# A change to a kernel

A Trainium2 kernel in Tile for eight cores. Each change is traced through the code before it is run; then its result is given, and at the end why.

## The inputs

From the reference program:

~~~python
kernel_name = 'mk_vit_tower_d1_tok_img256_2c0ea5'
~~~

The reference program's inputs, by name, type and shape, before any split over the cores:

~~~text
x: bfloat16 [4, 64, 512, 64]
L0_tok_W: bfloat16 [256, 1152]
L0_attn_W_qkv: bfloat16 [256, 768]
L0_attn_b_qkv: bfloat16 [768]
L0_attn_W_out: bfloat16 [256, 256]
L0_attn_b_out: bfloat16 [256]
L0_ffn_router_w: bfloat16 [8, 256]
L0_ffn_w1: bfloat16 [8, 256, 256]
L0_ffn_b1: bfloat16 [8, 256]
L0_ffn_w2: bfloat16 [8, 256, 256]
L0_ffn_b2: bfloat16 [8, 256]
~~~

## The kernel

This version passes the check below. Lines that stand in the diff are not repeated here, as marked.

~~~python
from contextlib import ExitStack
import ml_dtypes
import numpy as np
import concourse.bass as bass
import concourse.tile as tile
from concourse import mybir
from concourse.libnrt import PhysicalAddress, logical_to_physical_core_id
from concourse.replica_groups import get_dma_mask_from_physical
BF = mybir.dt.bfloat16
F32 = mybir.dt.float32
ACT = mybir.ActivationFunctionType
ALU = mybir.AluOpType
AX = mybir.AxisListType
PS = bass.MemoryType.PSUM
GROUPS = [list(range(8))]
ROWS = [
    (("R", 0), ("R", 8)), (("R", 2), ("R", 6)), (("R", 4), ("I", 4)), (("I", 2), ("I", 6)),
    (("R", 1), ("R", 7)), (("R", 3), ("R", 5)), (("I", 1), ("I", 7)), (("I", 3), ("I", 5)),
]
def _bf16(v):
    u = np.asarray(v, np.float32).view(np.uint32)
    r = (u + 0x7FFF + ((u >> 16) & 1)) & np.uint32(0xFFFF0000)
    return r.view(np.float32)
def _coef(kind, f, p):
    a = 2.0 * np.pi * ((f * p) % 16) / 16.0
    c = np.cos(a) if kind == "R" else -np.sin(a)
    return 0.0 if abs(c) < 1e-9 else c
def _dft_tables():
    scales = []
    for j in range(8):
        vals = sorted({abs(_coef(k, f, j)) for pr in ROWS for (k, f) in pr} - {0.0})
        s = np.linspace(1.0, 2.0, 20001)
        err = np.zeros_like(s)
        for v in vals:
            err = np.maximum(err, np.abs(_bf16((s * v).astype(np.float32)) / (s * v) - 1))
        scales.append(float(s[int(np.argmin(err))]))
    tab = np.zeros((8, 8, 2), np.float32)
    for j in range(8):
        for kt, pr in enumerate(ROWS):
            for h, (kind, f) in enumerate(pr):
                tab[j, kt, h] = _bf16(np.float32(scales[j] * _coef(kind, f, j)))
    return tab, scales
def _peer(arm, rank):
    node = arm.node_id_4
    logical = arm.logical - arm.logical % 8 + rank
    phys = logical_to_physical_core_id(logical, node, trn_type="TRN2")
    pa = PhysicalAddress.from_phys(phys, node_id=node)
    return pa, get_dma_mask_from_physical(arm.pa.phys, phys)
def _route(arm, src, dst):
    base, node = arm.logical - arm.logical % 8, arm.node_id_4
    a, b = (logical_to_physical_core_id(base + r, node, trn_type="TRN2") for r in (src, dst))
    return get_dma_mask_from_physical(a, b)
def input_shard_spec():
    return {"x": (("core_a", "core_b"), None, None, "hbm")}
def kernel(tc, ins, outs):
    nc = tc.nc
    x = ins["x"]
    out = outs[0]
    V, A, T, G, S = nc.vector, nc.scalar, nc.tensor, nc.gpsimd, nc.sync
    pid = nc.sync.partition_id()
    tab, scales = _dft_tables()
    cst = np.zeros((128, 128 + 64 + 64 + 4), np.float32)
    cst[:, 0:128] = np.eye(128)
    cst[:, 128:192] = np.concatenate([np.eye(64), np.eye(64)], 0)
    for j in range(8):
        for kt in range(8):
            col = 192 + (j // 2) * 16 + kt * 2 + j % 2
            sign = -1.0 if kt >= 4 and j % 2 else 1.0
            cst[0:64, col] = sign * tab[j, kt, 0]
            cst[64:128, col] = sign * tab[j, kt, 1]
    for p in range(36):
        cst[p, 256 + p % 4] = 1.0
    cst_d = nc.inline_tensor(cst.astype(ml_dtypes.bfloat16), name="dftconst")
    with ExitStack() as st:
        const = st.enter_context(tc.tile_pool(name="const", bufs=1))
        big = st.enter_context(tc.tile_pool(name="big", bufs=1))
        small = st.enter_context(tc.tile_pool(name="small", bufs=6))
        dram = st.enter_context(tc.tile_pool(name="dram", bufs=2, space=bass.MemoryType.DRAM))
        hA = big.tile([128, 16, 256], F32, name="hA")
        lnT = big.tile([128, 2, 2048], BF, name="lnT")
        q2T = big.tile([128, 2, 2048], BF, name="q2T")
        w1 = big.tile([128, 8, 2, 256], BF, name="w1")
        w2 = big.tile([128, 8, 2, 256], BF, name="w2")
        qp = st.enter_context(tc.tile_pool(name="qp", bufs=2))
        xst = ExitStack()
# ... lines 86 to 92 stand in the diff
        XR = [xp.tile([128, 8, 8, 32], BF, name=f"XR{c}") for c in range(4)]
        XA = xp.tile([128, 8, 32, 32], BF, name="XA")
        XB = xp.tile([128, 8, 32, 32], BF, name="XB")
        xr = x[0].rearrange("c (k q p) v -> q c k p v", k=32, q=2, p=8)
        Wqkv = const.tile([128, 2, 768], BF, name="Wqkv")
        Wo = const.tile([128, 2, 256], BF, name="Wo")
        for ch in range(4):
            ks = slice(8 * ch, 8 * ch + 8)
            S.dma_start(out=XR[ch][0:64], in_=xr[0, :, ks])
            A.dma_start(out=XR[ch][64:128], in_=xr[1, :, ks])
            if ch == 0:
# ... lines 104 to 131 stand in the diff
        scp = const.tile([128, 4], F32, name="scp")
        scm = const.tile([128, 4], F32, name="scm")
        for j in range(8):
            hs = slice(64 * (j % 2), 64 * (j % 2) + 64)
            G.memset(scp[hs, j // 2:j // 2 + 1], 1.0 / (4.0 * scales[j]))
            G.memset(scm[hs, j // 2:j // 2 + 1], -1.0 / (4.0 * scales[j]))
        WX = const.tile([128, 8, 256], BF, name="WX")
        Wqc = const.tile([128, 2, 256], BF, name="Wqc")
        WkA = const.tile([128, 2, 512], BF, name="WkA")
        bkv = const.tile([128, 512], BF, name="bkv")
        smT = const.tile([128, 38], BF, name="smT")
        b1f = const.tile([128, 16], F32, name="b1f")
        bq1 = const.tile([128, 2], F32, name="bq1")
        b2z = const.tile([128, 4, 256], BF, name="b2z")
        mskf = const.tile([128, 4], F32, name="mskf")
        kvr = const.tile([128, 516], F32, name="kvr")
        KVP = const.tile([128, 2, 258], F32, name="KVP")
        KVb = const.tile([128, 2, 256], BF, name="KVb")
        invn = const.tile([128, 16], F32, name="invn")
        def piece_even(ch, i):
            ks = slice(8 * ch, 8 * ch + 8)
            xq = XR[ch][:].rearrange("c k p v -> c p k v")
# ... lines 154 to 199 stand in the diff
                for par in range(2):
                    use = [kt for kt in range(4 * par, 4 * par + 4) if np.any(tab[2 * jp:2 * jp + 2, kt])]
                    for i, kt in enumerate(use):
                        T.matmul(pw[:, par, :], lhsT=M[:, 2 * kt:2 * kt + 2, :].rearrange("p q c -> p (q c)"),
                                 rhs=WT[:, kt, :], start=i == 0, stop=i == len(use) - 1)
                Es = prep.tile([128, 256], F32, name="Es", bufs=2)
# ... lines 206 to 263 stand in the diff
            ts = slice(512 * g, 512 * g + 512)
            q4 = []
            for c in range(2):
                pq = pqs[c]
                for h in range(2):
                    T.matmul(pq[:], lhsT=Wqc[:, h, 128 * c:128 * c + 128], rhs=lnT[:, h, ts],
                             start=h == 0, stop=h == 1)
                A.activation(q2T[:, c, ts], pq[:], ACT.Square, bias=bq1[:, c:c + 1], scale=1024.0)
                q4.append(qp.tile([128, 512], BF, name=f"q4{c}"))
                V.tensor_tensor(q4[c][:], q2T[:, c, ts], q2T[:, c, ts], ALU.mult)
            for tt in range(4):
                for c in range(2):
                    T.matmul(pn[:, tt:tt + 1], lhsT=q4[c][:, 128 * tt:128 * tt + 128],
                             rhs=ones[:, 0:1], start=c == 0, stop=c == 1)
            qs = small.tile([128, 4], F32, name="qs")
            V.tensor_scalar(qs[:], pn[:, 0:4], (1e-19 * 2.0 ** 20) ** 2, None, ALU.max)
            G.tensor_tensor(invn[:, 4 * g:4 * g + 4], qs[:], mhalf[:], ALU.pow)
# ... lines 281 to 287 stand in the diff
                for h in range(2):
                    T.transpose(PT[:, h, :], lnh[t][:, 128 * h:128 * h + 128], ident)
            def p_tok(t):
                j, o = t // 2, t % 2
                Xs = XA if o == 0 else XB
                for p in range(8):
                    T.matmul(PH[t % 3][:, 0:256], lhsT=Xs[:, p, 4 * j:4 * j + 4, :], rhs=WX[:, p, :],
                             start=p == 0, stop=p == 7)
            def p_keys(t):
                pk, ts = PK[t % 2], slice(128 * t, 128 * t + 128)
                T.matmul(pk[:, 0:512], lhsT=E0[:], rhs=bkv[:], start=True, stop=False)
                for h in range(2):
                    T.matmul(pk[:], lhsT=lnT[:, h, ts], rhs=WkA[:, h, :], start=False, stop=h == 1)
            def p_gram(t):
                for c in range(2):
# ... lines 303 to 309 stand in the diff
            def a_square(t):
                k2[t] = work.tile([128, 256], F32, name="k2")
                k2s[t] = small.tile([128, 1], F32, name="k2s")
                A.activation(k2[t][:], PK[t % 2][:, 0:256], ACT.Square, accum_out=k2s[t][:])
            def v_k2p(t):
                rk = small.tile([128, 1], F32, name="rk")
                V.tensor_scalar(k2s[t][:], k2s[t][:], 1e-7, None, ALU.add)
                V.reciprocal(rk[:], k2s[t][:])
                V.tensor_scalar(Zs[t % 4][:].rearrange("p (a f) -> p a f", a=4)[:, 0::3, :],
                                k2[t][:].rearrange("p (c f) -> p c f", c=2), rk[:], None, ALU.mult)
            def v_stats(t):
                st6 = small.tile([128, 6], F32, name="st6")
                V.bn_stats(st6[:], PH[t % 3][:, 0:256])
                mv[t] = small.tile([128, 2], F32, name="mv")
                V.bn_aggr(mv[t][:], st6[:])
            def v_vals(t):
                V.tensor_copy(Zs[t % 4][:, 128:384], PK[t % 2][:, 256:512])
            def v_h(t):
                V.tensor_tensor(hA[:, t, :], PH[t % 3][:, 0:256], boutb[:], ALU.add)
            def g_rstd(t):
                rstd[t] = small.tile([128, 1], F32, name="rstd")
                nmr[t] = small.tile([128, 1], F32, name="nmr")
                G.tensor_scalar(mv[t][:, 1:2], mv[t][:, 1:2], 1e-5, None, ALU.add)
                G.tensor_tensor(rstd[t][:], mv[t][:, 1:2], mhalf[:, 0:1], ALU.pow)
# ... lines 334 to 374 stand in the diff
                if c == 0:
                    A.activation(KVP[:, c, 0:256], psG[c][:, lo:lo + 256], ACT.Copy)
                else:
                    V.tensor_copy(KVP[:, c, 0:256], psG[c][:, lo:lo + 256])
                V.scalar_tensor_tensor(junk[:], psG[c][:, gr:gr + 128], 1.0, identf[:], ALU.mult, ALU.mult,
                                       accum_out=KVP[:, c, 256:257])
            G.memset(KVP[:, :, 257:258], 0.0)
            for arm in tc.SwitchCoreId([mybir.EngineType.Pool], n=256):
                pa, mask = _peer(arm, (arm.logical % 8) ^ 1)
                kcc.remote_dma(kvr[:], KVP[:].rearrange("p c f -> p (c f)"), remote_sem=kcc.sems[0],
                               pid=pa.pnc, routing_id=pa.rid, dma_engine_mask=mask)
                kcc.wait_inc(kcc.sems[0], bin(mask).count("1"), acquire=[kvr[:]])
            kvst.close()
            queries(0, [PH[0], PH[1]], PK[0])
            queries(1, [PH[2], PH[0]], PK[1])
            KVs = work.tile([128, 2, 258], F32, name="KVs", bufs=1)
            rn = small.tile([128, 2], F32, name="rn")
            kv2 = kvr[:].rearrange("p (c f) -> p c f", c=2)
            V.tensor_tensor(rn[:], KVP[:, :, 256], kv2[:, :, 256], ALU.add)
            V.tensor_scalar(rn[:], rn[:], 1e-24, None, ALU.max)
            G.tensor_tensor(rn[:], rn[:], mhalf[:, 0:2], ALU.pow)
            V.tensor_tensor(KVs[:, :, 0:256], KVP[:, :, 0:256], kv2[:, :, 0:256], ALU.add)
            for c in range(2):
                V.tensor_scalar(KVb[:, c, :], KVs[:, c, 0:256], rn[:, c:c + 1], 1.0 / 64.0, ALU.mult, ALU.mult)
# ... lines 399 to 411 stand in the diff
                G.memset(cw[:], 0.0)
# ... lines 413 to 437 stand in the diff
                        A.activation(l2[:], hA[:, 4 * g + tt, :], ACT.Identity, bias=s2[:, tt:tt + 1], scale=rs[:, tt:tt + 1])
                        for h in range(2):
# ... lines 440 to 448 stand in the diff
                    for h in range(2):
                        T.matmul(pL[:, tt, :], lhsT=xT[:, h, 128 * t:128 * t + 128], rhs=rw[:, h, :], start=h == 0, stop=h == 1)
                L = fp.tile([128, 4, 8], F32, name="L")
                V.tensor_copy(L[:], pL)
                sel, mx = [], []
                for i in range(2):
                    m = small.tile([128, 4], F32, name=f"m{i}")
                    V.tensor_reduce(m[:], L[:], AX.X, ALU.max)
                    eq = fp.tile([128, 4, 8], F32, name=f"eq{i}")
                    V.tensor_tensor(eq[:], L[:], m[:].unsqueeze(2).broadcast_to([128, 4, 8]), ALU.is_equal)
                    V.tensor_tensor(eq[:], eq[:], revi[:], ALU.mult)
                    r = small.tile([128, 4], F32, name=f"r{i}")
                    V.tensor_reduce(r[:], eq[:], AX.X, ALU.max)
                    V.tensor_tensor(eq[:], revi[:], r[:].unsqueeze(2).broadcast_to([128, 4, 8]), ALU.is_equal)
                    sel.append(eq)
                    mx.append(m)
                    if i == 0:
                        V.scalar_tensor_tensor(L[:], eq[:], -3.0e38, L[:], ALU.mult, ALU.add)
                gap = small.tile([128, 4], F32, name="gap")
                V.tensor_tensor(gap[:], mx[0][:], mx[1][:], ALU.subtract)
                th = small.tile([128, 4], F32, name="th")
                A.activation(th[:], gap[:], ACT.Tanh, scale=0.5)
                wt = [small.tile([128, 4], F32, name=f"wt{i}") for i in range(2)]
                V.tensor_scalar(wt[0][:], th[:], 0.5, 0.5, ALU.mult, ALU.add)
                V.tensor_scalar(wt[1][:], th[:], -0.5, 0.5, ALU.mult, ALU.add)
                for i in range(2):
                    V.tensor_tensor(sel[i][:], sel[i][:], wt[i][:].unsqueeze(2).broadcast_to([128, 4, 8]), ALU.mult)
                V.tensor_tensor(cw[:, 0:32].rearrange("p (e t) -> p t e", t=4), sel[0][:], sel[1][:], ALU.add)
                G.tensor_copy(cw[:, 32:36], s2[:])
                pc = PU[:, 0, 0, :]
                T.transpose(pc, cw[:], ident)
# ... lines 480 to 499 stand in the diff
                    rank = arm.logical % 8
                    if rank:
                        pa, mask = _peer(arm, 0)
                        occ.remote_dma(stg[:, rank, sl], stg[:, 0, sl], remote_sem=occ.sems[i],
                                       pid=pa.pnc, routing_id=pa.rid, dma_engine_mask=mask)
                    else:
# ... lines 506 to 552 stand in the diff
~~~

## The check

Each version is built for the chip and then run in the instruction-level simulator with its race detector on. The run must end, and the outputs must be finite and agree with the reference within bounds. A version can fail by a data race, a semaphore race, a deadlock, NaN or inf, wrong values, a read of memory that it has not written, or a refusal by the build. The simulator fills memory that was never written with NaN and refuses most reads of bytes that still belong to an earlier tile. Tile gives a tile its slot at its first write; tiles of one tag take their slots in the order in which the code first writes them, while other ready work may be reordered; a deadlock over slots is found when the kernel is built.

## Change 1, to the kernel above

~~~diff
--- before.py
+++ after.py
@@ -86,7 +86,7 @@
         xp = xst.enter_context(tc.tile_pool(name="xp", bufs=1))
         work = xst.enter_context(tc.tile_pool(name="work", bufs=3))
         cb = const.tile([128, 260], BF, name="cb")
-        A.dma_start(out=cb[:], in_=cst_d[:, :])
+        S.dma_start(out=cb[:], in_=cst_d[:, :])
         ident = cb[:, 0:128]
         Wn = const.tile([128, 2, 1152], BF, name="Wn")
         S.dma_start(out=Wn[:], in_=ins["L0_tok_W"][:, :].rearrange("(h p) f -> p h f", p=128))
@@ -104,28 +104,19 @@
                 S.dma_start(out=Wqkv[:], in_=ins["L0_attn_W_qkv"][:, :].rearrange("(h p) f -> p h f", p=128))
         S.dma_start(out=Wo[:], in_=ins["L0_attn_W_out"][:, :].rearrange("(h p) f -> p h f", p=128))
         sm = const.tile([38, 128], BF, name="sm")
-        G.dma_start(out=sm[0:16, :], in_=ins["L0_ffn_b1"][:, :].rearrange("e (h p) -> (e h) p", p=128))
-        G.dma_start(out=sm[16:22, :], in_=ins["L0_attn_b_qkv"][:].rearrange("(a p) -> a p", p=128))
-        G.dma_start(out=sm[22:38, :], in_=ins["L0_ffn_router_w"][:, :].rearrange("e (h p) -> (e h) p", p=128))
         bkrow = const.tile([1, 256], BF, name="bkrow")
-        G.dma_start(out=bkrow[:], in_=ins["L0_attn_b_qkv"][256:512].unsqueeze(0))
         boutb = const.tile([128, 256], BF, name="boutb")
-        G.dma_start(out=boutb[:], in_=ins["L0_attn_b_out"][:].partition_broadcast(128))
         xe = const.tile([64, 32], BF, name="xe")
-        G.dma_start(out=xe[:], in_=x[0, :, 511, :])
         b2r = const.tile([128, 256], BF, name="b2r")
         S.dma_start(out=w1[:], in_=ins["L0_ffn_w1"][:, :, :].rearrange("e (h p) f -> p e h f", p=128))
         S.dma_start(out=w2[:], in_=ins["L0_ffn_w2"][:, :, :].rearrange("e (h p) f -> p e h f", p=128))
         E0 = const.tile([128, 128], BF, name="E0")
-        G.memset(E0[:], 0.0)
-        G.memset(E0[0:1, :], 1.0)
+        V.memset(E0[:], 0.0)
+        V.memset(E0[0:1, :], 1.0)
         mhalf = const.tile([128, 4], F32, name="mhalf")
         G.memset(mhalf[:], -0.5)
         ones = const.tile([128, 128], BF, name="ones")
-        G.memset(ones[:], 1.0)
-        G.memset(b2r[:], 0.0)
-        G.memset(b2r[32:64, :], 1.0)
-        G.dma_start(out=b2r[0:32, :], in_=ins["L0_ffn_b2"][:, :].unsqueeze(1).broadcast_to([8, 4, 256]))
+        V.memset(ones[:], 1.0)
         identf = const.tile([128, 128], F32, name="identf")
         revi = const.tile([128, 4, 8], F32, name="revi")
         Zs = [work.tile([128, 512], BF, name=f"Z{i}", bufs=1) for i in range(4)]
@@ -154,46 +145,53 @@
             d, sl = i % 2, i // 2
             src = d ^ sl
             V.tensor_copy(XA[64 * d:64 * d + 64, sl::2, ks, :], xq[64 * src:64 * src + 64, d::2])
-        def piece_odd_first(ch, i):
+        def piece_odd_first(ch, q):
+            i, hf = q // 2, q % 2
             ks = slice(8 * ch, 8 * ch + 8)
             xq = XR[ch][:].rearrange("c k p v -> c p k v")
-            A.activation(XB[64 * i:64 * i + 64, i::2, ks, :], xq[64:128, i::2], ACT.Copy)
-        def piece_odd_second(ch, i):
+            sl = slice(i + 4 * hf, i + 4 * hf + 3, 2)
+            A.activation(XB[64 * i:64 * i + 64, sl, ks, :], xq[64:128, sl], ACT.Copy)
+        def piece_odd_second(ch, q):
+            i, hf = q // 2, q % 2
             xq = XR[ch][:].rearrange("c k p v -> c p k v")
             d, lo = 1 - i, 1 if ch == 0 else 0
-            G.tensor_copy(XB[64 * d:64 * d + 64, i::2, 8 * ch + lo - 1:8 * ch + 7, :], xq[0:64, d::2, lo:8, :])
+            dst = XB[64 * d:64 * d + 64, i + 4 * hf:i + 4 * hf + 3:2]
+            G.tensor_copy(dst[:, :, 8 * ch + lo - 1:8 * ch + 7, :], xq[0:64, d + 4 * hf:d + 4 * hf + 3:2, lo:8, :])
             if ch == 3:
-                G.tensor_copy(XB[64 * d:64 * d + 64, i::2, 31, :], xe[:].unsqueeze(1).broadcast_to([64, 4, 32]))
+                G.tensor_copy(dst[:, :, 31, :], xe[:].unsqueeze(1).broadcast_to([64, 2, 32]))
         with tc.tile_pool(name="prep", bufs=1) as prep, \
-                tc.tile_pool(name="mj", bufs=4) as mjp, \
                 tc.tile_pool(name="pps", bufs=1, space=PS) as pps:
-            swb = pps.tile([128, 4, 256], BF, name="swb")
-            swf = pps.tile([128, 2, 256], F32, name="swf")
+            warm = pps.tile([128, 512], F32, name="warm")
+            for _ in range(10):
+                T.matmul(warm[:], lhsT=E0[:], rhs=ones[:].unsqueeze(1).broadcast_to([128, 4, 128]), start=True, stop=True)
             WT = prep.tile([128, 8, 256], BF, name="WT")
             gidx = {("R", f): f for f in range(9)}
             gidx.update({("I", f): 9 + f for f in range(9)})
             Wg = Wn[:].rearrange("p h (g c) -> p h g c", c=64)
             Wp = prep.tile([128, 8, 2, 2, 64], BF, name="Wp")
             Ms = []
+            for jp in range(4):
+                M = prep.tile([128, 16, 64], BF, name=f"M{jp}")
+                cf = cb[:, 192 + 16 * jp:192 + 16 * jp + 16]
+                (V if jp < 1 else G).tensor_tensor(
+                    M[:], cf.unsqueeze(2).broadcast_to([128, 16, 64]),
+                    cb[:, 128:192].unsqueeze(1).broadcast_to([128, 16, 64]), ALU.mult)
+                Ms.append(M)
             for kt, (a, b) in enumerate(ROWS):
                 ga, gb = gidx[a], gidx[b]
                 V.tensor_copy(Wp[:, kt], Wg[:, :, ga:gb + 1:gb - ga, :])
-            for jp in range(4):
-                M = mjp.tile([128, 16, 64], BF, name="M")
-                cf = cb[:, 192 + 16 * jp:192 + 16 * jp + 16]
-                (V if jp < 2 else G).tensor_tensor(
-                    M[:], cf.unsqueeze(2).broadcast_to([128, 16, 64]),
-                    cb[:, 128:192].unsqueeze(1).broadcast_to([128, 16, 64]), ALU.mult)
-                Ms.append(M)
-            for kt in range(8):
-                pt = pps.tile([128, 256], BF, name="pt", bufs=2)
-                for h in range(2):
-                    T.transpose(pt[:, 128 * h:128 * h + 128],
-                                Wp[:, kt, h].rearrange("p g c -> p (g c)"), ident)
-                if kt % 2 == 0:
-                    A.activation(WT[:, kt, :], pt[:], ACT.Copy)
+            for k2 in range(4):
+                pt = pps.tile([128, 2, 256], BF, name="pt", bufs=3)
+                for i in range(2):
+                    for h in range(2):
+                        T.transpose(pt[:, i, 128 * h:128 * h + 128],
+                                    Wp[:, 2 * k2 + i, h].rearrange("p g c -> p (g c)"), ident)
+                if k2 % 2 == 0:
+                    A.activation(WT[:, 2 * k2:2 * k2 + 2, :], pt[:], ACT.Copy)
                 else:
-                    V.tensor_copy(WT[:, kt, :], pt[:])
+                    V.tensor_copy(WT[:, 2 * k2:2 * k2 + 2, :], pt[:])
+            for i in range(4):
+                piece_even(0, i)
             for jp in range(4):
                 M = Ms[jp]
                 pw = pps.tile([128, 2, 256], F32, name="pw", bufs=4)
@@ -206,58 +204,23 @@
                 A.activation(Es[:], pw[:, 0, :], ACT.Identity, scale=scp[:, jp:jp + 1])
                 for sl, sc in enumerate((scp, scm)):
                     V.scalar_tensor_tensor(WX[:, 2 * jp + sl, :], pw[:, 1, :], sc[:, jp:jp + 1], Es[:], ALU.mult, ALU.add)
-            for i in range(4):
-                piece_even(0, i)
-            for i in range(2):
-                piece_odd_first(0, i)
-                piece_odd_second(0, i)
-            G.tensor_copy(identf[:], ident)
-            G.tensor_copy(mskf[:], cb[:, 256:260])
-            for e in range(8):
-                G.memset(revi[:, :, e], float(8 - e))
-            T.transpose(swb[:, 0, 0:38], sm[:], cb[0:38, 0:38])
-            A.activation(smT[:], swb[:, 0, 0:38], ACT.Copy)
-            A.activation(b1f[:], smT[:, 0:16], ACT.Copy)
-            msum = prep.tile([128, 2, 2], F32, name="msum")
+            for q in range(4):
+                piece_odd_first(0, q)
+                piece_odd_second(0, q)
+            msum = const.tile([128, 2, 2], F32, name="msum")
             mj = prep.tile([128, 256], BF, name="mjunk")
             for t in (1, 0):
                 for h in range(2):
                     A.activation(mj[:], Wqkv[:, h, 256 * t:256 * t + 256], ACT.Copy, scale=1.0 / 256.0,
                                  accum_out=msum[:, h, t:t + 1])
-            for h in range(2):
-                V.tensor_scalar(WkA[:, h, 0:256], Wqkv[:, h, 256:512], msum[:, h, 1:2], None, ALU.subtract)
-            bks = prep.tile([1, 2], F32, name="bks")
-            A.activation(mj[0:1, :], bkrow[:], ACT.Copy, scale=1.0 / 256.0, accum_out=bks[:, 0:1])
             G.memset(bkv[:], 0.0)
-            V.tensor_scalar(bkv[0:1, 0:256], bkrow[:], bks[:, 0:1], None, ALU.subtract)
-            WvT = prep.tile([128, 2, 256], BF, name="WvT")
-            for c in range(2):
-                for h in range(2):
-                    T.transpose(swb[:, 1 + c, 128 * h:128 * h + 128],
-                                Wqkv[:, h, 512 + 128 * c:512 + 128 * c + 128], ident)
-                A.activation(WvT[:, c, :], swb[:, 1 + c, :], ACT.Copy)
-            for h in range(2):
-                for c in range(2):
-                    T.matmul(swf[:, h, :], lhsT=WvT[:, c, 128 * h:128 * h + 128], rhs=Wo[:, c, :],
-                             start=c == 0, stop=c == 1)
-                A.activation(WkA[:, h, 256:512], swf[:, h, :], ACT.Copy)
-            bvB = prep.tile([128, 2, 128], BF, name="bvB")
-            bvf = prep.tile([128, 2], F32, name="bvf")
-            G.tensor_copy(bvf[:], smT[:, 20:22])
-            for c in range(2):
-                G.tensor_scalar(bvB[:, c, :], ones[:], bvf[:, c:c + 1], None, ALU.mult)
-            for c in range(2):
-                T.matmul(swf[:, 0, :], lhsT=bvB[:, c, :], rhs=Wo[:, c, :], start=c == 0, stop=c == 1)
-            V.tensor_copy(bkv[0:1, 256:512], swf[0:1, 0, :])
-            for h in range(2):
-                G.tensor_scalar(Wqc[:, h, :], Wqkv[:, h, 0:256], msum[:, h, 0:1], None, ALU.subtract)
-            T.matmul(swf[:, 1, 0:2], lhsT=ones[:], rhs=smT[:, 16:18], start=True, stop=True)
-            bm = prep.tile([128, 2], F32, name="bm")
-            A.activation(bm[:], swf[:, 1, 0:2], ACT.Copy, scale=1.0 / 256.0)
-            G.tensor_tensor(bm[:, 0:1], bm[:, 0:1], bm[:, 1:2], ALU.add)
-            G.tensor_scalar(bq1[:], smT[:, 16:18], bm[:, 0:1], 1024.0, ALU.subtract, ALU.mult)
-            for tt in range(4):
-                G.tensor_scalar(b2z[:, tt, :], b2r[:], mskf[:, tt:tt + 1], None, ALU.mult)
+            G.dma_start(out=sm[0:16, :], in_=ins["L0_ffn_b1"][:, :].rearrange("e (h p) -> (e h) p", p=128))
+            G.dma_start(out=sm[16:22, :], in_=ins["L0_attn_b_qkv"][:].rearrange("(a p) -> a p", p=128))
+            G.dma_start(out=sm[22:38, :], in_=ins["L0_ffn_router_w"][:, :].rearrange("e (h p) -> (e h) p", p=128))
+            G.dma_start(out=bkrow[:], in_=ins["L0_attn_b_qkv"][256:512].unsqueeze(0))
+            G.dma_start(out=boutb[:], in_=ins["L0_attn_b_out"][:].partition_broadcast(128))
+            G.dma_start(out=xe[:], in_=x[0, :, 511, :])
+            bks = const.tile([1, 2], F32, name="bks")
         kvst = ExitStack()
         kcc = kvst.enter_context(tc.collective(replica_groups=GROUPS, shared_outs=[kvr[:]], sems=1, stream="kv"))
         def queries(g, pqs, pn):
@@ -281,7 +244,7 @@
         with tc.tile_pool(name="s1ps", bufs=1, space=PS, reuse_waits="tile") as sp:
             psG = [sp.tile([128, 512], F32, name=f"psG{c}") for c in range(2)]
             PH = [sp.tile([128, 512], F32, name=f"PH{i}") for i in range(3)]
-            PT = sp.tile([128, 2, 128], BF, name="PT")
+            PT = sp.tile([128, 4, 128], BF, name="PT")
             PK = [sp.tile([128, 512], F32, name=f"PK{i}") for i in range(2)]
             mv, lnh, nmr, rstd, k2, k2s = {}, {}, {}, {}, {}, {}
             def p_trans(t):
@@ -303,7 +266,7 @@
                     T.matmul(psG[c][:, 0:384], lhsT=Zs[t % 4][:, 384 * c:384 * c + 128],
                              rhs=Zs[t % 4][:, 128 * c:128 * c + 384], start=t == 0, stop=t == 15)
             def a_lnT(t):
-                A.activation(lnT[:, :, 128 * t:128 * t + 128], PT[:], ACT.Copy)
+                A.activation(lnT[:, :, 128 * t:128 * t + 128], PT[:, 0:2, :], ACT.Copy)
             def a_norm(t):
                 lnh[t] = work.tile([128, 256], BF, name="lnh")
                 A.activation(lnh[t][:], PH[t % 3][:, 0:256], ACT.Identity, bias=nmr[t][:], scale=rstd[t][:])
@@ -334,41 +297,83 @@
                 G.tensor_scalar(nmr[t][:], mv[t][:, 0:1], rstd[t][:], -1.0, ALU.mult, ALU.mult)
             def g_hv(t):
                 G.tensor_tensor(hA[:, t, :], hA[:, t, :], Zs[t % 4][:, 128:384], ALU.add)
+            WvT = work.tile([128, 2, 256], BF, name="WvT", bufs=1)
+            bm = work.tile([128, 2], F32, name="bm", bufs=1)
+            junkr = work.tile([1, 256], BF, name="junkr", bufs=1)
+            G.memset(b2r[:], 0.0)
+            G.memset(b2r[32:64, :], 1.0)
+            def small_weights():
+                T.transpose(PT[:, 0, 0:38], sm[:], cb[0:38, 0:38])
+                A.activation(smT[:], PT[:, 0, 0:38], ACT.Copy)
+                A.activation(b1f[:], smT[:, 0:16], ACT.Copy)
+                for c in range(2):
+                    for h in range(2):
+                        T.transpose(PT[:, 2 * c + h, :], Wqkv[:, h, 512 + 128 * c:512 + 128 * c + 128], ident)
+                A.activation(WvT[:].rearrange("p c f -> p (c f)"), PT[:].rearrange("p c f -> p (c f)"), ACT.Copy)
+                for h in range(2):
+                    for c in range(2):
+                        T.matmul(psG[0][:, 256 * h:256 * h + 256], lhsT=WvT[:, c, 128 * h:128 * h + 128], rhs=Wo[:, c, :],
+                                 start=c == 0, stop=c == 1)
+                for c in range(2):
+                    T.matmul(psG[1][0:1, 0:256], lhsT=smT[:, 20 + c:21 + c], rhs=Wo[:, c, :], start=c == 0, stop=c == 1)
+                T.matmul(psG[1][:, 256:258], lhsT=ones[:], rhs=smT[:, 16:18], start=True, stop=True)
+                A.activation(bm[:], psG[1][:, 256:258], ACT.Copy, scale=1.0 / 256.0)
+                for h in range(2):
+                    V.tensor_scalar(WkA[:, h, 0:256], Wqkv[:, h, 256:512], msum[:, h, 1:2], None, ALU.subtract)
+                A.activation(junkr[:], bkrow[:], ACT.Copy, scale=1.0 / 256.0, accum_out=bks[:, 0:1])
+                V.tensor_scalar(bkv[0:1, 0:256], bkrow[:], bks[:, 0:1], None, ALU.subtract)
+                A.activation(WkA[:, :, 256:512], psG[0][:].rearrange("p (h f) -> p h f", h=2), ACT.Copy)
+                V.tensor_copy(bkv[0:1, 256:512], psG[1][0:1, 0:256])
+            def late_weights(i):
+                if i == 0:
+                    G.dma_start(out=b2r[0:32, :], in_=ins["L0_ffn_b2"][:, :].unsqueeze(1).broadcast_to([8, 4, 256]))
+                    G.tensor_tensor(bm[:, 0:1], bm[:, 0:1], bm[:, 1:2], ALU.add)
+                    G.tensor_scalar(bq1[:], smT[:, 16:18], bm[:, 0:1], 1024.0, ALU.subtract, ALU.mult)
+                    G.tensor_copy(identf[:], ident)
+                    G.tensor_copy(mskf[:], cb[:, 256:260])
+                    for e in range(8):
+                        G.memset(revi[:, :, e], float(8 - e))
+                elif i < 3:
+                    G.tensor_scalar(Wqc[:, i - 1, :], Wqkv[:, i - 1, 0:256], msum[:, i - 1, 0:1], None, ALU.subtract)
+                else:
+                    tt = i - 3
+                    G.tensor_scalar(b2z[:, tt, :], b2r[:], mskf[:, tt:tt + 1], None, ALU.mult)
             E = mybir.EngineType
             with tc.manual_schedule(engines={E.PE, E.Activation, E.DVE, E.Pool}):
                 for s in range(19):
                     ch, i = s // 4 + 1, s % 4
                     t2 = 2 <= s < 18
-                    if s < 12:
-                        if i < 2:
-                            piece_odd_second(ch, i)
                     if t2:
                         p_trans(s - 2)
                         a_lnT(s - 2)
                     if s < 16:
                         p_tok(s)
+                    if s == 1:
+                        small_weights()
                     if 1 <= s < 17:
                         a_norm(s - 1)
-                    if s < 12 and i % 2 == 0:
-                        piece_odd_first(ch, i // 2)
                     if t2:
                         p_keys(s - 2)
                         a_square(s - 2)
-                    if s >= 3:
+                    if s < 12:
+                        piece_odd_first(ch, i)
+                    if 3 <= s < 19:
+                        v_vals(s - 3)
                         v_k2p(s - 3)
+                        g_hv(s - 3)
+                    if s < 12:
+                        piece_odd_second(ch, i)
+                    if s < 16:
+                        v_stats(s)
+                        g_rstd(s)
                     if s < 12:
                         piece_even(ch, i)
                     if s < 16:
-                        v_stats(s)
-                        g_rstd(s)
-                    if s >= 3:
+                        v_h(s)
+                    if 3 <= s < 19:
                         p_gram(s - 3)
-                    if t2:
-                        v_vals(s - 2)
-                    if s < 16:
-                        v_h(s)
-                    if t2:
-                        g_hv(s - 2)
+                    if 11 < s < 19:
+                        late_weights(s - 12)
             junk = work.tile([128, 128], F32, name="junk", bufs=1)
             for c in range(2):
                 lo, gr = (128, 0) if c == 0 else (0, 256)
@@ -399,13 +404,13 @@
         xst.close()
         late = st.enter_context(tc.tile_pool(name="late", bufs=1))
         stg = late.tile([128, 8, 4096], BF, name="stg")
-        xT = late.tile([128, 2, 2048], BF, name="xT")
+        xT = lnT
         ov = out[:, :, :].flatten().rearrange("(r v j k x) -> k v r j x", r=8, v=32, j=8, k=4, x=512)
         with tc.tile_pool(name="fps", bufs=1, space=PS, reuse_waits="tile") as sp, \
                 tc.tile_pool(name="ffn", bufs=2) as fp, \
-                tc.collective(replica_groups=GROUPS, shared_outs=[stg[:]], sems=5, stream="out") as occ:
+                tc.collective(replica_groups=GROUPS, shared_outs=[stg[:]], sems=6, stream="out") as occ:
             state = {}
-            PB = sp.tile([128, 512], F32, name="PB")
+            PB = sp.tile([128, 2, 256], F32, name="PB")
             PU = sp.tile([128, 2, 2, 128], BF, name="PU")
             def prelim(g):
                 cw = fp.tile([128, 128], BF, name="cw")
@@ -413,25 +418,26 @@
                 rs = small.tile([128, 4], F32, name="rs")
                 s2 = small.tile([128, 4], F32, name="s2")
                 s1 = small.tile([128, 4], F32, name="s1")
-                acc = sp.tile([128, 4, 256], F32, name="acc", bufs=2)
-                for tt in range(4):
-                    for c in range(2):
-                        T.matmul(acc[:, tt, :], lhsT=q2T[:, c, 512 * g + 128 * tt:512 * g + 128 * tt + 128], rhs=KVb[:, c, :],
-                                 start=c == 0, stop=c == 1)
-                yield
-                for tp in range(2):
+                def stats(tp):
                     ps = slice(2 * tp, 2 * tp + 2)
                     mvg = small.tile([128, 2, 2], F32, name="mvg")
                     for i in range(2):
                         t = 4 * g + 2 * tp + i
-                        V.scalar_tensor_tensor(hA[:, t, :], acc[:, 2 * tp + i, :], invn[:, t:t + 1], hA[:, t, :], ALU.mult, ALU.add)
+                        for c in range(2):
+                            T.matmul(PB[:, i, :], lhsT=q2T[:, c, 128 * t:128 * t + 128], rhs=KVb[:, c, :],
+                                     start=c == 0, stop=c == 1)
+                    for i in range(2):
+                        t = 4 * g + 2 * tp + i
+                        V.scalar_tensor_tensor(hA[:, t, :], PB[:, i, :], invn[:, t:t + 1], hA[:, t, :], ALU.mult, ALU.add)
+                    for i in range(2):
+                        t = 4 * g + 2 * tp + i
                         st6 = small.tile([128, 6], F32, name="st6")
                         V.bn_stats(st6[:], hA[:, t, :])
                         V.bn_aggr(mvg[:, i, :], st6[:])
                     V.tensor_scalar(rs[:, ps], mvg[:, :, 1], 1e-5, None, ALU.add)
                     G.tensor_tensor(rs[:, ps], rs[:, ps], mhalf[:, 0:2], ALU.pow)
                     V.scalar_tensor_tensor(s2[:, ps], mvg[:, :, 0], -1.0, rs[:, ps], ALU.mult, ALU.mult)
-                    yield
+                def norm(tp):
                     for i in range(2):
                         tt = 2 * tp + i
                         l2 = fp.tile([128, 256], BF, name="l2")
@@ -440,9 +446,16 @@
                             T.transpose(PU[:, h, i, :], l2[:, 128 * h:128 * h + 128], ident)
                     t0 = 512 * g + 256 * tp
                     A.activation(xT[:, :, t0:t0 + 256], PU[:].rearrange("p h t k -> p h (t k)"), ACT.Copy)
-                    yield
-                G.tensor_scalar(s1[:], rs[:], 1.0, None, ALU.add)
-                pL = PB[:, 0:32].rearrange("p (t e) -> p t e", t=4)
+                stats(0)
+                yield
+                stats(1)
+                yield
+                norm(0)
+                yield
+                norm(1)
+                V.tensor_scalar(s1[:], rs[:], 1.0, None, ALU.add)
+                yield
+                pL = PB[:, 0, 0:32].rearrange("p (t e) -> p t e", t=4)
                 rw = smT[:, 22:38].rearrange("p (e h) -> p h e", h=2)
                 for tt in range(4):
                     t = 4 * g + tt
@@ -480,20 +493,37 @@
                 cT = fp.tile([128, 128], BF, name="cT")
                 V.tensor_copy(cT[:], pc)
                 cB = fp.tile([128, 8, 512], BF, name="cB")
-                if g == 0:
+                cd = dram.tile([32, 128], BF, name="cd")
+                A.dma_start(out=cd[:, :], in_=cT[0:32, :])
+                A.dma_start(out=cB[:].rearrange("p e t -> p (e t)"),
+                            in_=cd[:, :].rearrange("a b -> (a b)").partition_broadcast(128))
+                state[g] = (cT, cB, s1)
+                yield
+            hTs = {}
+            def up(g, e):
+                ts = slice(512 * g, 512 * g + 512)
+                hT = fp.tile([128, 2, 512], BF, name="hT", bufs=14)
+                for m in range(2):
+                    pg = sp.tile([128, 512], F32, name="pg", bufs=3)
+                    for h in range(2):
+                        T.matmul(pg[:], lhsT=w1[:, e, h, 128 * m:128 * m + 128], rhs=xT[:, h, ts], start=h == 0, stop=h == 1)
+                    A.activation(hT[:, m, :], pg[:], ACT.Gelu, bias=b1f[:, 2 * e + m:2 * e + m + 1])
+                V.tensor_tensor(hT[:], hT[:], state[g][1][:, e, :].unsqueeze(1).broadcast_to([128, 2, 512]), ALU.mult)
+                hTs[g, e] = hT
+            def down(g, tts):
+                cT, _, s1 = state[g]
+                acc = sp.tile([128, 2, 256], F32, name="acc", bufs=3)
+                T.matmul(acc[:, 0:len(tts), :], lhsT=cT[:], rhs=b2z[:, tts[0]:tts[-1] + 1, :],
+                         start=True, stop=False, skip_group_check=True)
+                for i, tt in enumerate(tts):
                     for e in range(8):
-                        pc = PB
-                        for tt in range(4):
-                            T.matmul(pc[:, 128 * tt:128 * tt + 128], lhsT=ident[:, 4 * e + tt:4 * e + tt + 1].broadcast_to([128, 128]),
-                                     rhs=cT[:], start=True, stop=True)
-                        V.tensor_copy(cB[:, e, :], pc[:])
-                else:
-                    cd = dram.tile([32, 128], BF, name="cd")
-                    S.dma_start(out=cd[:, :], in_=cT[0:32, :])
-                    S.dma_start(out=cB[:].rearrange("p e t -> p (e t)"),
-                                in_=cd[:, :].rearrange("a b -> (a b)").partition_broadcast(128))
-                state[g] = (acc, cT, cB, s1)
-                yield
+                        for m in range(2):
+                            T.matmul(acc[:, i, :], lhsT=hTs[g, e][:, m, 128 * tt:128 * tt + 128], rhs=w2[:, e, m, :],
+                                     start=False, stop=e == 7 and m == 1, skip_group_check=True)
+                    yield
+                for i, tt in enumerate(tts):
+                    V.scalar_tensor_tensor(stg[:, 0, 1024 * g + 256 * tt:1024 * g + 256 * tt + 256], hA[:, 4 * g + tt, :],
+                                           s1[:, tt:tt + 1], acc[:, i, :], ALU.mult, ALU.add)
             def chunk(i, g, lo, n):
                 sl = slice(1024 * g + lo, 1024 * g + lo + n)
                 for arm in tc.SwitchCoreId([mybir.EngineType.Pool], n=256):
@@ -506,47 +536,35 @@
                         occ.wait_entry_barrier(synchronizes=[stg[:, 1:8, sl]])
                         inc = sum(bin(_route(arm, r, 0)).count("1") for r in range(1, 8))
                         occ.wait_inc(occ.sems[i], inc, acquire=[stg[:, 1:8, sl]])
+                step = min(n, 512)
                 with tc.If(pid == 0):
-                    for jj in range(lo // 512, (lo + n) // 512):
+                    for c0 in range(lo, lo + n, step):
                         for k in range(4):
-                            S.dma_start(out=ov[k, :, :, 2 * g + jj, :],
-                                        in_=stg[32 * k:32 * k + 32, :, 1024 * g + 512 * jj:1024 * g + 512 * jj + 512])
+                            S.dma_start(out=ov[k, :, :, 2 * g + c0 // 512, c0 % 512:c0 % 512 + step],
+                                        in_=stg[32 * k:32 * k + 32, :, 1024 * g + c0:1024 * g + c0 + step])
             for _ in prelim(0):
                 pass
             for g in (2, 3):
-                queries(g, [sp.tile([128, 512], F32, name="pg", bufs=2) for _ in range(2)], PB)
+                queries(g, [sp.tile([128, 512], F32, name="pg", bufs=3) for _ in range(2)],
+                        sp.tile([128, 512], F32, name="acc", bufs=3))
+            pre = prelim(1)
+            for e in range(8):
+                up(0, e)
+                next(pre, None)
             for g in range(4):
-                nxt = prelim(g + 1) if g < 3 else iter(())
-                acc, cT, cB, s1 = state.pop(g)
-                ts = slice(512 * g, 512 * g + 512)
-                for tp in range(2):
-                    T.matmul(acc[:, 2 * tp:2 * tp + 2, :], lhsT=cT[:], rhs=b2z[:, 2 * tp:2 * tp + 2, :],
-                             start=True, stop=False, skip_group_check=True)
-                hs = {}
-                for e in range(9):
-                    if e < 8:
-                        hT = fp.tile([128, 2, 512], BF, name="hT", bufs=5)
-                        for m in range(2):
-                            pg = sp.tile([128, 512], F32, name="pg", bufs=2)
-                            for h in range(2):
-                                T.matmul(pg[:], lhsT=w1[:, e, h, 128 * m:128 * m + 128], rhs=xT[:, h, ts], start=h == 0, stop=h == 1)
-                            A.activation(hT[:, m, :], pg[:], ACT.Gelu, bias=b1f[:, 2 * e + m:2 * e + m + 1])
-                        hS = fp.tile([128, 2, 512], BF, name="hS", bufs=3)
-                        V.tensor_tensor(hS[:], hT[:], cB[:, e, :].unsqueeze(1).broadcast_to([128, 2, 512]), ALU.mult)
-                        hs[e] = hS
-                    if e:
-                        hS = hs.pop(e - 1)
-                        for tt in range(4):
-                            for m in range(2):
-                                T.matmul(acc[:, tt, :], lhsT=hS[:, m, 128 * tt:128 * tt + 128], rhs=w2[:, e - 1, m, :],
-                                         start=False, stop=e == 8 and m == 1, skip_group_check=True)
-                    if e < 8:
-                        next(nxt, None)
-                for tt in range(4):
-                    V.scalar_tensor_tensor(stg[:, 0, 1024 * g + 256 * tt:1024 * g + 256 * tt + 256], hA[:, 4 * g + tt, :],
-                                           s1[:, tt:tt + 1], acc[:, tt, :], ALU.mult, ALU.add)
+                pre = prelim(g + 2) if g < 2 else iter(())
                 if g < 3:
+                    e = 0
+                    for tts in ((0, 1), (2, 3)):
+                        for _ in down(g, tts):
+                            up(g + 1, e)
+                            next(pre, None)
+                            up(g + 1, e + 1)
+                            next(pre, None)
+                            e += 2
                     chunk(g, g, 0, 1024)
                 else:
-                    chunk(3, 3, 0, 512)
-                    chunk(4, 3, 512, 512)
+                    for i, (tts, lo, n) in enumerate((((0, 1), 0, 512), ((2,), 512, 256), ((3,), 768, 256))):
+                        for _ in down(g, tts):
+                            pass
+                        chunk(3 + i, g, lo, n)
~~~

### Trace

1. Hunks in order.
- `cb` load moves from the Activation queue to SP. The six small `G.dma_start` loads move down; the E0 and ones memsets go to `V`; the `b2r` memsets and load move down.
- `piece_odd_first`/`piece_odd_second` now take `q` in 0..3 (halves of the `p` index of XB). In prep, `swb`/`swf` go, `warm` comes, `pt` has bufs=3, and M becomes four named tiles. `msum` and `bks` move to const.
- `PT` becomes [128,4,128]. New `small_weights`, `late_weights`, junkr; WvT and bm move to work. The 19-step manual loop is reordered.
- FFN: `xT = lnT`, sems=6, PB [128,2,256], `stats`/`norm` in prelim, cB always through DRAM, `up`/`down`, hT bufs=14, acc and pg bufs=3, and a last chunk split in three.

2. PSUM banks, 2 KiB each. Prep: warm 1, pt 3 (1 KiB padded to a bank), pw 4, total 8. s1ps: psG 2, PH 3, PT 1, PK 2, total 8. fps: PB 1, PU 1, pg 3, acc 3, total 8. All fit in the eight banks the Trainium skill's PSUM page gives.

3. New operands in prep. `warm[:]` takes 512 fp32 columns from `ones` broadcast as [128,4,128], one bank. E0 and ones are written by `V.memset` before the matmuls, and nothing reads `warm`. The `pt` transposes write whole 128-column even runs. No fault.

4. Who writes XB? For chunk `ch`, `piece_odd_first` writes k in 8ch..8ch+7 on partitions `64 * i`, p of parity i. `piece_odd_second` writes the other half, d = 1-i, p of parity i, but k in `8 * ch + lo - 1:8 * ch + 7`, shifted one down.
- Chunk 0, lo=1: k = 0..6.
- Chunk 1, lo=0: k = 7..14.
- Chunk 2: k = 15..22. Chunk 3: k = 23..30, and 31 from `xe`.
So k=7 on the shifted half comes only from chunk 1.

5. Which q writes which p? q=0: i=0, hf=0, d=1, p=0,2 on partitions 64..127. q=1: p=4,6 on the same partitions. q=2: i=1, d=0, p=1,3 on partitions 0..63. q=3: p=5,7 on partitions 0..63. Source slices `d + 4*hf : +3 : 2` give two entries each, matching the destination.

6. Who reads XB, and when? `p_tok(t)` with odd t reads `Xs[:, p, 4 * j:4 * j + 4, :]`, all p, all 128 partitions. For t=1, j=0: k=0..3, covered by chunk 0 in prep. For t=3, j=1: k=4..7, so k=7 is needed from chunk 1's four shifted pieces.

7. Do those pieces precede `p_tok(3)`? In the loop, `ch, i = s // 4 + 1, s % 4`. Step 0 runs `piece_odd_second(1, 0)`, step 1 q=1, step 2 q=2. At s=3 the order in the text is `p_trans(1)`, `a_lnT(1)`, `p_tok(3)`, `a_norm(2)`, ..., and only after `g_hv(0)` does `piece_odd_second(1, 3)` come. So `p_tok(3)` stands before the writer of XB[0:64, 5 and 7, k=7].
The removed code ran `piece_odd_second(ch, i)` for i < 2 at the top of the step, so both pieces were in by s=1. That margin is gone.

8. Could something else fill those bytes? `piece_odd_first` with i=1 writes partitions 64..127 for odd p; with i=0 it writes partitions 0..63 for even p only. Chunk 0's shifted pieces end at k=6. No memset of XB is printed, and no printed line closes it. Could the engine order rescue it? The dependency is tracked from the traced order, so the later Pool copy becomes a write after a read and is held until the matmul has read. The order is therefore definite, not a race: the p=5 and p=7 matmuls of `p_tok(3)` read 64 partitions × 32 elements each of never-written memory.
The same happens at s=7 for k=15 and at s=11 for k=23. `p_tok(15)` needs k=31, done at s=11, and is safe.

9. XA: `piece_even(ch, 3)` lands at s=4ch-1, after that step's `p_tok`, while chunk ch is first read at s=4ch. `piece_odd_first(ch, 3)` also lands at 4ch-1 and is first read at 4ch+1. Both hold.

10. The other reordered work. `p_keys(0)` is at s=2, after `small_weights` at s=1 has filled WkA and row 0 of bkv; the rest of bkv has the memset. PT is used by `small_weights` at s=1 and by `p_trans(0)` at s=2. psG is first accumulated at s=3 with start=True. `v_vals(s-3)` reads PK[(s-3)%2] before `p_keys(s-1)` overwrites it a step later. `p_gram(s-3)` follows both Zs writers in its step, and `g_hv(s-3)` follows `v_h(s-3)`. These are in order. `late_weights` runs i=0..6, covering b2z 0..3 and both Wqc halves before `queries(0, ...)`.

11. psG[1] holds the row result in 0:256, then a `start=True` matmul into 256:258. The Trainium skill's PSUM page says this clears bits and not data; the first group has ended, so the row survives.

12. FFN. `xT = lnT`: `prelim(0)` overwrites columns 0..511, while `queries(2)` and `queries(3)` read columns 1024..2047, and groups 0 and 1 were read earlier. hT: `up(1, 6)` is the fifteenth tile of 14 slots; it comes after the tt=3 matmuls, the last reads of hT (0,0). cT bufs=2: the fifth `next` of prelim(2) writes the third cT, after the second `down(0, ...)` has begun and read cT(0). Semaphore indices 3, 4, 5 fit sems=6. The middle lines of prelim's routing block are printed; parts of `a_norm` and collective setup are not.

13. Space: FFN adds 12 KiB of hT/hS (28 against 16) and drops 8 KiB of xT; the total cannot be formed from the print.

14. Forecast: the first failure expected is at s=3, certain on every schedule: `p_tok(3)` reads XB k=7, p=5 and 7, partitions 0..63, before `piece_odd_second(1, 3)` writes them. The bytes are NaN fill, so NaN in PH[0] would be the consequence; the fault itself is a read of memory never written.

Verdict before the run: it reads memory that it has not written, or goes out of bounds (chance of passing: 4 in 100).

### Result

The version read memory that it had not written, or went out of bounds.

~~~text
concourse.bass_interp.WorkerFailure: Worker process crashed during simulation: 1 (exit code 1), 2 (exit code 1), 3 (exit code 1), 4 (exit code 1), 5 (exit code 1), 6 (exit code 1), 7 (exit code 1), 8 (exit code 1)
Worker 1 raised RuntimeError: Attempt to read data for sbuf tensor XB_130 (id: 18) accessed memory that's partially uninitialized
(The other workers' errors are in this exception's `raised`, and on stderr.)
~~~

## Trying a fix

Steps 7 and 8 found this fault: the message's `XB_130`, "partially uninitialized", fits `p_tok(3)` reading `k=7` before `piece_odd_second(1, 3)`. The repair must trace that Pool copy before the odd `p_tok` of its step. One move also mends `p_tok(7)` and `p_tok(11)`, and keeps the quarter-sized pieces.

~~~diff
--- before.py
+++ after.py
@@ -347,4 +347,6 @@
                         p_trans(s - 2)
                         a_lnT(s - 2)
+                    if s < 12:
+                        piece_odd_second(ch, i)
                     if s < 16:
                         p_tok(s)
@@ -362,6 +364,4 @@
                         v_k2p(s - 3)
                         g_hv(s - 3)
-                    if s < 12:
-                        piece_odd_second(ch, i)
                     if s < 16:
                         v_stats(s)
~~~

At steps 3, 7 and 11 the fourth shifted piece now precedes `p_tok(s)`, so k=7, 15 and 23 are complete and the matmul waits for the copy. On Pool the piece only moves ahead of `g_hv(s-3)`, and it needs nothing but `XR` and `xe`, so no cycle arises. No tile or semaphore count changes. The remaining risk is a second fault in the reworked FFN half, where slot reuse and the three last chunks have not been run. Chance of passing: 84 in 100.

The patched version passed the check.

With the message, the pass bears out that the four shifted pieces of a chunk must be traced before the odd `p_tok` that reads their first k; the patched version was not run on a chip. The patch cures the fault and keeps the smaller pieces. At s = 3, 7 and 11 the matmuls for p = 5 and 7 need a Pool copy of the same step; before change 1 the last such copy stood two steps earlier. Issuing each piece one step earlier, the first of chunk 1 ahead of the loop, should also mend it.

## Why change 1 failed

The deciding rule is that a read needs a value written earlier in the traced order; a writer traced later is only held back behind the read. It comes from the code and the message. Before the change the whole shifted pieces stood at the top of the steps with i < 2, the last of them two steps ahead of their first odd reader. The message names no instruction, but XB is read only by the odd `p_tok` calls, and `p_tok(3)` is the first of them that the traced order leaves short. On a chip the matmul would take whatever those SBUF bytes held, so the result would be harmed (not run).

The trace in hindsight. The forecast was right, and steps 6 to 8 decided it. The recounts of XB halves, s = 7 and s = 11, PSUM banks, the fifteenth hT and the fifth `next` hold. Step 12 is false in "parts of `a_norm` and collective setup are not" printed: the two lines of `a_norm` and both `tc.collective(...)` calls, for `kcc` and `occ`, stand in the diff. Step 13 is false in "the total cannot be formed from the print": every line marked as left out of the kernel stands in a hunk of the diff, so each pool's `bufs` and each tile's shape can be read and summed. The verdict did not rest on either. The pass of the patched version, which keeps the other printed changes, shows that what steps 9 to 13 weigh holds no second fault for the check; it says nothing for a chip.

To carry over. When producer pieces are spread over more steps of a manually ordered loop, work out from the shifted index which pieces each consumer reads, and check that every one of them is traced before that consumer, in an earlier step or higher up in the same step, at each chunk boundary.
